# A change to a kernel

A Trainium2 kernel in raw Bass. Each change is traced through the code before it is run; then its result is given, and at the end why.

## The inputs

From the reference program:

~~~python
kernel_name = 'mk_xattn_ffn_d4_seqx_r8_e29c04'
~~~

The reference program's inputs, by name, type and shape:

~~~text
x: float32 [4, 512, 128]
ctx_1024: float32 [4, 77, 128]
mask_1x1xSxS2_fk1: float32 [1, 1, 512, 77]
mask_BxS2_bk1: bool [4, 77]
L0_xattn_Wq: float32 [128, 128]
L0_xattn_bq: float32 [128]
L0_xattn_Wk: float32 [128, 128]
L0_xattn_bk: float32 [128]
L0_xattn_Wv: float32 [128, 128]
L0_xattn_bv: float32 [128]
L0_xattn_Wo: float32 [128, 128]
L0_xattn_bo: float32 [128]
L0_ffn_gate_w: float32 [8, 128]
L0_ffn_w_up: float32 [8, 256, 128]
L0_ffn_w_down: float32 [8, 128, 256]
L0_ffn_expert_bias: float32 [8]
L1_xattn_Wq: float32 [128, 1024]
L1_xattn_Wkv: float32 [128, 2048]
L1_xattn_Wout: float32 [1024, 128]
L1_xattn_bout: float32 [128]
L1_ffn_gate_w: float32 [8, 128]
L1_ffn_gate_b: float32 [8]
L1_ffn_w1: float32 [8, 512, 128]
L1_ffn_b1: float32 [8, 512]
L1_ffn_w2: float32 [8, 128, 512]
L1_ffn_b2: float32 [8, 128]
L2_xattn_Wq: float32 [128, 1024]
L2_xattn_Wkv: float32 [128, 2048]
L2_xattn_Wo: float32 [1024, 128]
L2_xattn_bo: float32 [128]
L2_ffn_w1_w: float32 [512, 128]
L2_ffn_w1_s: float32 [512]
L2_ffn_w2_w: float32 [512, 128]
L2_ffn_w2_s: float32 [512]
L2_ffn_h1_w: float32 [512, 512]
L2_ffn_h1_s: float32 [512]
L2_ffn_h2_w: float32 [512, 512]
L2_ffn_h2_s: float32 [512]
L2_ffn_w3_w: float32 [128, 512]
L2_ffn_w3_s: float32 [128]
L3_xattn_Wq: float32 [128, 512]
L3_xattn_Wk: float32 [128, 512]
L3_xattn_Wv: float32 [128, 512]
L3_xattn_Wo: float32 [512, 128]
L3_xattn_bo: float32 [128]
L3_ffn_centroids: float32 [8, 128]
L3_ffn_w1: float32 [8, 128, 512]
L3_ffn_b1: float32 [8, 512]
L3_ffn_w2: float32 [8, 512, 128]
L3_ffn_b2: float32 [8, 128]
L3_ffn_gamma: float32 [8, 128]
L3_ffn_beta: float32 [8, 128]
~~~

## The kernel

This version passes the check below. Parts that the changes do not touch are left out, as marked.

~~~python
from contextlib import ExitStack
import numpy as np
import concourse.bass as bass
from concourse import mybir
F32 = mybir.dt.float32
F32R = mybir.dt.float32r
I32 = mybir.dt.int32
U32 = mybir.dt.uint32
U8 = mybir.dt.uint8
ALU = mybir.AluOpType
ACT = mybir.ActivationFunctionType
ET = mybir.EngineType
AX = mybir.AxisListType.X
P = 128
NT = 16
KEYS = 77
NB = 4
BK = NB * KEYS
NE = 8
EROWS = 2048 + P
SPARE = NE * EROWS
EPS = 1e-5
ROW = P + 4
VC = P + 16
TOK, FIRST, W0, W1 = P, P + 1, P + 2, P + 3
DUMP = 2 * 2048
YROWS = DUMP + 8 * P
HEADS = (16, 16, 16, 8)
ROUTED = (0, 1, 3)
TOPK = {0: 2, 1: 1, 3: 1}
HID = {0: 256, 1: 512, 3: 512}
BLOCKS = {0: 39, 1: 23, 3: 23}
GATE = {0: 0, 1: 1, 3: 2}
GROUPS = ([(0, 6), (6, 12), (12, 16)], [(0, 6), (6, 12), (12, 16)], [(0, 6), (6, 12), (12, 16)], [(0, 6), (6, 8)])
ON_DVE = (0, 6, 16, 6)
def spans(L):
    nt = -(-HEADS[L] * KEYS // P)
    return [list(range(0, 3)), *(list(range(q, min(q + 4, nt))) for q in range(3, nt, 4))]
def needs(L, q):
    last = min(P * spans(L)[q][-1] + P, HEADS[L] * KEYS) - 1
    return next(k for k, (_, h1) in enumerate(GROUPS[L]) if last < h1 * KEYS)
def part_of(L, part):
    return [0] if part == 0 else range(1, len(GROUPS[L]))
class Signal:
    def __init__(self, ctx, nc, name, events):
        self.sem = ctx.enter_context(nc.semaphore(name))
        self.value = {e: n + 1 for n, e in enumerate(events)}
        self.n = 0
    def at(self, *event):
        return self.sem, self.value[event]
    def up(self, *event):
        self.n += 1
        assert self.value[event] == self.n, (event, self.n)
        return self.sem
class Own:
    def __init__(self, ctx, nc, name):
        self.sem = ctx.enter_context(nc.semaphore(name))
        self.n = 0
    def at(self, n):
        return self.sem, n
    def up(self):
        self.n += 1
        return self.sem
class Transfers:
    def __init__(self, ctx, nc, name, events, ring):
        events = list(events)
        self.sems = [ctx.enter_context(nc.semaphore(f"{name}{k}")) for k in range(ring)]
        self.nth = {e: n for n, e in enumerate(events)}
        self.total = len(events)
    def at(self, *event):
        n = self.nth[event]
        return self.sems[n % len(self.sems)], 16 * (n // len(self.sems) + 1)
    def up(self, *event):
        return self.sems[self.nth[event] % len(self.sems)]
    def before(self, *event):
        n = self.nth[event]
        return self.sems[n % len(self.sems)], 16 * (n // len(self.sems))
    def ends(self):
        for k, s in enumerate(self.sems):
            n = len(range(k, self.total, len(self.sems)))
            if n:
                yield s, 16 * n
class Engine:
    def __init__(self, e):
        self.e, self.known = e, {}
    def wait_ge(self, sem, value):
        if value > self.known.get(id(sem), 0):
            self.known[id(sem)] = value
            self.e.wait_ge(sem, value)
def make_plan():
    plan = []
    sides = {}
    def put(*piece):
        plan.append(piece)
    def side(name, pieces):
        sides.setdefault(name, []).extend(pieces)
    def tick(n=1):
        for _ in range(n):
            for q in sides.values():
                if q and isinstance(q[0], int):
                    q[0] -= 1
                    if not q[0]:
                        q.pop(0)
                elif q:
                    plan.append(q.pop(0))
    def drain(*names):
        while any(sides.get(n) for n in (names or list(sides))):
            for n in names or list(sides):
                while sides.get(n) and isinstance(sides[n][0], int):
                    sides[n].pop(0)
                if sides.get(n):
                    plan.append(sides[n].pop(0))
    def norm_rows(u, L, g, near=(3, 9)):
        return [("ln", u, L, g, 0), ("ln", u, L, g, 1), ("ln", u, L, g, 2), near[0], ("ln", u, L, g, 3),
                ("ln", u, L, g, 4), ("ln", u, L, g, 5), ("ln", u, L, g, 6), ("ln", u, L, g, 7), near[1]]
    def backs(L, g):
        return [("back", L, g, c) for c in range(TOPK[L])]
    def combs(L, g):
        return [("comb", L, g, c) for c in range(TOPK[L])]
    def before(L, g):
        out = []
        if L in (1, 2):
            out += backs(L - 1, g) if g == 0 else [*backs(L - 1, g), 12]
            out += combs(L - 1, g)
        out += [*norm_rows("q", L, g), ("xt", "q", L, g)]
        if L == 0:
            out += [6, ("wq", g)]
        return out + ([("load", f"L{L + 1}k")] if g == 3 and L < 3 else [])
# ... lines 129 to 145 left out
    def keyside(L, v):
        out = []
        nh = HEADS[L]
        for q in range(nh // 8 + 1):
            if q < nh // 8:
                out.append(("prod", L, v, q))
            if q:
                out += [("fold", L, v, h) for h in range(8 * q - 8, 8 * q)]
        if v == 0:
            out += [("vwt", L, n, q) for n in range(NB) for q in range(len(spans(L)))]
        return out
    def live(s, *pieces):
        return [(*w[:-1], s - w[-1]) for w in pieces if 0 <= s - w[-1] < NT]
# ... lines 159 to 236 left out
        def until(*piece):
            if piece in rest:
                for p in rest[:rest.index(piece) + 1]:
                    put(*p)
                del rest[:rest.index(piece) + 1]
        def now(*pieces):
            for p in pieces:
                put(*p)
# ... lines 245 to 296 left out
    def woven(a, b):
        a, b = ([p for p in q if not isinstance(p, int)] for q in (a, b))
        n = 0
        for k, piece in enumerate(a):
            put(*piece)
            while n < len(b) * (k + 1) // len(a):
                put(*b[n])
                n += 1
        for piece in b[n:]:
            put(*piece)
    def values_and_rows(L):
        side_work = keyside(L, 0)
        vwt = [p for p in side_work if p[0] == "vwt"]
        norm = [p for p in norm_rows("q", L, 0) if not isinstance(p, int)]
        for piece in [*backs(L - 1, 0), *(p for p in side_work if p[0] != "vwt"), *combs(L - 1, 0), *norm[:2],
                      *vwt[:3], *norm[2:], *vwt[3:6], ("xt", "q", L, 0), *vwt[6:]]:
            put(*piece)
    def experts(L):
        nbk = BLOCKS[L]
        put("first", L)
        for s in range(nbk + 3):
            if s + 4 < nbk:
                put("block", L, s + 4)
            for d, what in enumerate(("X", "U", "H", "D")):
                if 0 <= s - d < nbk:
                    put(what, L, s - d)
# ... lines 323 to 328 left out
    def values(n):
        out = [("a0", n), 5] if n else []
        out += [("vbd", n), 6]
        for q in range(len(spans(0))):
            out += [("vw0", n, q), 3]
        return out
# ... lines 335 to 367 left out
    for piece in keyside(3, 0):
# ... lines 369 to 378 left out
def program(nc, D, O):
    with ExitStack() as ctx:
        body(nc, ctx, D, O)
def body(nc, ctx, D, O):
    plan = make_plan()
    def events(kind, *last):
        for k, *at in plan:
            if k == kind and (not last or at[-1] in last):
                yield tuple(at[:-1]) if last else tuple(at)
    def signal(name, *of):
        return Signal(ctx, nc, name, of[0] if len(of) == 1 and not isinstance(of[0], str) else events(*of))
    def ring(kinds, banks):
        turn = [p for p in plan if p[0] in kinds]
        return {p: banks[n % len(banks)] for n, p in enumerate(turn)}
    bank = [ctx.enter_context(nc.psum_tensor(f"bank{i}", [P, 512], F32))[:, :] for i in range(8)]
    nth_s = [p for p in plan if p[0] == "S"]
    bank_s = {p: n % (3 if p[1] == 0 else 4) for n, p in enumerate(nth_s)}
    bank_t = ring(("xt", "wq", "T", "Ot"), (4, 5))
    bank_k = ring(("k0", "v0", "fold", "vwt"), (0, 1, 2, 3))
    bank_x, bank_u, bank_h, bank_d = (ring((n,), b) for n, b in
                                      (("X", (6, 7)), ("U", (0, 1)), ("H", (2, 3)), ("D", (4, 5))))
    bank_f = ring(("mid",), (0, 1))
    bank_y = ring(("down",), (6, 7))
    OUT, MISC, SIDE = 6, 7, 3
    top = [-(-nc.sbuf_base // 64) * 64]
    def put(name, shape, dt=F32, at=None):
        n = int(np.prod(shape[1:])) * (1 if dt == U8 else 4)
        o = top[0] if at is None else at
        if at is None:
            top[0] += -(-n // 32) * 32
        t = nc.alloc_sbuf_tensor_at("s_" + name, shape, dt, offset=o)
        return t[tuple(slice(None) for _ in shape)]
# ... lines 411 to 430 left out
    gamT = put("gamT", [P, 8])
    betT = put("betT", [P, 8])
# ... lines 433 to 445 left out
    OH = put("OH", [P, 2, NT, 8])
    POS = put("POS", [P, NT, 8])
# ... lines 448 to 458 left out
    je = put("je", [P, 40], I32)
# ... lines 460 to 479 left out
    GM = put("GM", [P, 4, 512])
    VWf = put("VW", [P, NB * 10 * VC])
    VW = VWf[:, 0:NB * 10 * P].rearrange("p (n t c) -> p n t c", n=NB, c=P)
    VV = VWf.rearrange("p (n t c) -> p n t c", n=NB, c=VC)
    A = put("A", [P, NB, 16 * KEYS])
    at_s = top[0]
    S = [put(f"S{i}", [P, 16 * KEYS]) for i in range(3)]
    PT = [put(f"PT{i}", [P, 10, P]) for i in range(2)]
    xe = [put(f"xe{i}", [P, ROW]) for i in range(6)]
    xeT = [put(f"xeT{i}", [P, P]) for i in range(2)]
    yo = [put(f"yo{i}", [P, P]) for i in range(6)]
    Vbd = [put(f"Vbd{i}", [P, 16 * KEYS], at=at_m + 64 * KEYS * i) for i in range(2)]
    VWT = put("VWT", [P, NB, 16 * KEYS], at=at_s)
    hs, hT = ([put(f"h{n}{i}", [P, 512], at=at_s + 4096 * m + 2048 * i) for i in range(2)]
              for m, n in enumerate("sT"))
    at_f = at_k + 4 * 4 * 512
    fh, fl = ([put(f"f{n}{i}", [P, 4, 512], F32R, at=at_f + 16384 * i + 8192 * m) for i in range(3)]
              for m, n in enumerate("hl"))
    ff = [[put(f"ff{i}{m}", [P, 4, 512], at=at_f + 16384 * i + 8192 * m) for m in range(2)] for i in range(3)]
    ft = [put(f"ft{i}", [P, 512], at=at_f + 49152 + 2048 * i) for i in range(2)]
    f32t = [put(f"f32t{i}", [P, 512], at=at_f + 49152 + 4096 + 2048 * i) for i in range(4)]
    ob, oT = ([yb[k][:, i, :] for i in (0, 1)] for k in (0, 1))
    hh = put("hh", [P, 4096], F32R, at=at_m)
    hl = put("hl", [P, 4096], F32R, at=at_m + 16384)
    xf = [put(f"xf{i}", [P, 4, P], at=at_k + 2048 * i) for i in range(4)]
    up_w = {0: arena[:, 0:2048], 1: moe1, 3: moe1}
    down_w = {0: arena[:, 2048:4096], 1: moe2, 3: moe2}
    O1, O2, O5 = 0, 512, 5120
    xs, ys = {}, {}
    for L in ROUTED:
        xs[L] = nc.dram_tensor(f"xs_L{L}", [SPARE + P, ROW], F32, kind="Internal").ap()
        ys[L] = nc.dram_tensor(f"ys_L{L}", [YROWS, P], F32, kind="Internal").ap()
    def flat(ap):
        return ap.rearrange("p a b -> p (a b)")
    def rep(ap, n, at):
        v = ap.unsqueeze(at)
        shape = list(v.shape)
        shape[at] = n
        return v.broadcast_to(shape)
    def whole(t):
        return t[tuple(slice(None) for _ in t.shape)]
    LOADS = {
# ... lines 522 to 539 left out
    for L in (1, 2, 3):
# ... lines 541 to 543 left out
    load_sem = {name: ctx.enter_context(nc.semaphore("load_" + name)) for name in LOADS}
    def loaded(name):
        return load_sem[name], 16 * len(LOADS[name])
    def by_act(L, v):
        return v == 1 and L < 3
    def even_left(L, v, q):
        return prod_odd.at(L, v, q) if by_act(L, v) else prod_even.at(L, v, q)
    def on_dve_vwt(L, n, q):
        return (n * len(spans(L)) + q) % 2 == 1 if L == 3 else n == NB - 1
    k0_sum, v0_sum, vw0_sum = signal("k0_sum", "k0"), signal("v0_sum", "v0"), signal("vw0_sum", "vw0")
    prod_sum, fold_sum, vwt_sum = (signal(n + "_sum", n) for n in ("prod", "fold", "vwt"))
    xt_sum, wq_sum = signal("xt_sum", "xt"), signal("wq_sum", "wq")
    scores, turned, att_sum = signal("scores", "S"), signal("turned", "T"), signal("att_sum", "O")
    o_turned, wo_sum = signal("o_turned", "Ot"), signal("wo_sum", "Wo")
    gates, counted, tallied = signal("gates", "route", 0), signal("counted", "route", 9), signal("tallied", "sched", 0)
    x_sum, u_sum, h_sum, d_sum = (signal(n + "_sum", n) for n in ("X", "U", "H", "D"))
    gate_sum = signal("gate_sum", ((g, o, n) for k, *a in plan if k == "up" for g, o in [a] for n in (1, 2)))
    mid_sum, down_sum = signal("mid_sum", "mid"), signal("down_sum", "down")
    masks = signal("masks", "init")
    k0_key, a0_made = signal("k0_key", "k0"), signal("a0_made", "a0")
    prod_even = signal("prod_even", (a for a in events("prod") if not by_act(*a[:2])))
    fold_dve = signal("fold_dve", (a for a in events("fold") if a[1] == 0 and a[2] % 2 == 0))
# ... lines 566 to 576 left out
    tails = signal("tails", "sched", 2)
    block_row, block_expert = signal("block_row", "sched", 5), signal("block_expert", "sched", 6)
    cleared = signal("cleared", "sched", 7)
    tok_made = signal("tok_made", "tok")
    weighed = signal("weighed", "weigh", 2)
    tags = signal("tags", "X")
    x_back, u_back = signal("x_back", "X"), signal("u_back", (a for a in events("U") if a[0] != 0))
    y_made = signal("y_made", "D")
    comb = signal("comb", "comb")
    split_lo = signal("split_lo", "split")
    gated, low = signal("gated", "up"), signal("low", ((k, *a) for k, *a in plan if k == "up" or k == "mid" and a[0] == 0))
    scaled = signal("scaled", "down")
    ot_made = signal("ot_made", "Ot")
# ... lines 590 to 593 left out
    deviation = signal("deviation", "ln", 2)
    xhat = signal("xhat", (a[:3] for a in events("ln") if a[0] == "x" and a[3] == 7))
    xt_made, wq_made = signal("xt_made", "xt"), signal("wq_made", "wq")
    probs, pt_made = signal("probs", "E"), signal("pt_made", "T")
    sig_exp = signal("sig_exp", "sigm")
    hs_made, ht_made = signal("hs_made", (a for a in events("U") if a[0] == 0)), signal("ht_made", "H")
    split_hi = signal("split_hi", "split")
    gate_act = signal("gate_act", "up")
    high = signal("high", ((k, *a) for k, *a in plan if k == "up" or k == "mid" and a[0] == 0))
    mid_act = signal("mid_act", "mid")
    alpha_exp = signal("alpha_exp", (a[:2] for a in events("weigh") if a[0] == 3 and a[2] == 0))
    tok_sum = signal("tok_sum", "tok")
    filled, vbd_made = signal("filled", "init"), signal("vbd_made", "vbd")
# ... lines 607 to 618 left out
    for kind in ("xt", "S", "back", "X", "wq"):
        for n, at in enumerate(a for a in events(kind) if kind != "S" or a[2] == 0):
            use[kind, at] = n
    for n, at in enumerate(a for a in events("xt") if a[0] == "q"):
        use["xTq", at] = n
    for n, at in enumerate(a for a in events("xt") if a[0] == "r"):
# ... lines 625 to 627 left out
    use.update({("gate", a): n for n, a in enumerate(r_of)})
    tile = [(L, i) for L in range(4) for i in range(NT)]
    nth = {t: n for n, t in enumerate(tile)}
    y_of = list(events("back"))
    blocks = [(L, j) for L in ROUTED for j in range(BLOCKS[L])]
    block_n = {b: n for n, b in enumerate(blocks)}
    def xTq_of(L, g):
        return xTq[use["xTq", ("q", L, g)] % 2]
    def xTr_of(L, g):
        return xf[g] if L == 2 else xTr[use["gate", ("r", L, g)] % 2]
    def x_before(L, i):
        if L == 0:
            return loaded(f"x{i // 4}")
        if L == 3:
            return x_ffn.at(i)
        return comb.at(L - 1, i // 4, TOPK[L - 1] - 1)
    def key_ready(L, n):
        return a0_made.at(n) if L == 0 else fold_act.at(L, 1, HEADS[L] - 1)
    def s_left(L, i, k):
        if L in (0, 2):
            return moved.at(L, i, k)
        if GROUPS[L][k][0] < ON_DVE[L]:
            return shifted.at(L, i, k)
        return probs.at(L, i, k)
    def vwt_left(L, n, q):
        return vwt_dve.at(L, n, q) if on_dve_vwt(L, n, q) else vwt_act.at(L, n, q)
    def fold_left(L, v, h):
        return fold_act.at(L, v, h) if v == 1 or h % 2 else fold_dve.at(L, v, h)
    def value_ready(L, n):
        if L == 0:
            return [vw0_made.at(n, len(spans(0)) - 1)]
        nq = len(spans(L))
        return [vwt_left(L, n, q) for q in range(nq)]
    def tensor_program():
        pe = Engine(nc.tensor)
        empty = {}
        mm, turn = nc.tensor.matmul, nc.tensor.transpose
        expert = {}
        def free(b):
            if b in empty:
                pe.wait_ge(*empty[b])
        def expert_of(L, j):
            pe.wait_ge(*block_expert.at(L))
            expert[j] = nc.values_load(je[0:1, j:j + 1], engines=[ET.PE], min_val=0, max_val=NE - 1,
                                       skip_runtime_bounds_check_because="by construction")
        for piece in plan:
            kind, *at = piece
            if kind == "k0":
                b = bank_k[piece]
                pe.wait_ge(*loaded("k0"))
                mm(bank[b][:, 0:BK], wk[:, 0:P], ctxT, start=True, stop=True).then_inc(k0_sum.up(), 1)
                empty[b] = k0_key.at()
            elif kind == "v0":
                b = bank_k[piece]
                pe.wait_ge(*loaded("v0"))
                mm(bank[b][:, 0:BK], wv[:, 0:P], ctxT, start=True, stop=True).then_inc(v0_sum.up(), 1)
                empty[b] = v0_val.at()
            elif kind == "vw0":
# ... lines 686 to 792 left out
            elif kind == "Wo":
                i, = at
                pe.wait_ge(*ot_made.at(i))
                pe.wait_ge(*loaded("v0"))
                free(SIDE)
                mm(bank[SIDE][:, 0:P], oT[i % 2], wo[:, 0, :], start=True, stop=True).then_inc(wo_sum.up(i), 1)
                empty[SIDE] = x_att.at(0, i)
            elif kind == "route":
                L, g, st = at
                if st == 0:
                    pe.wait_ge(*xt_made.at("r", L, g))
                    pe.wait_ge(*loaded("const"))
                    free(MISC)
                    for t in range(4):
# ... lines 807 to 810 left out
                elif st == 9:
# ... lines 812 to 815 left out
                    mm(bank[MISC][:, 192:224], tri, asg, start=True, stop=False)
                    mm(bank[MISC][:, 192:224], ones, flat(Eb), start=False, stop=True).then_inc(counted.up(L, g), 1)
                    empty[MISC] = placed.at(L, g)
            elif kind == "tok":
                pe.wait_ge(*loaded("const"))
                pe.wait_ge(*filled.at())
                free(MISC)
                mm(bank[MISC][:, 0:1], tri, ones[:, 0:1], start=True, stop=True).then_inc(tok_sum.up(), 1)
                empty[MISC] = tok_made.at()
            elif kind == "sched":
                L, st = at
                if st == 0:
                    pe.wait_ge(*assigned.at(L, 3))
                    free(OUT)
                    mm(bank[OUT][:, 0:8], ones, Sg, start=True, stop=True).then_inc(tallied.up(L), 1)
                    empty[OUT] = tails.at(L)
            elif kind == "X":
                L, j = at
                b, n = bank_x[piece], block_n[L, j]
                pe.wait_ge(*block_in.at(L, j))
                free(b)
                turn(bank[b][:, 0:P], xe[n % 6][:, 0:P], ident).then_inc(x_sum.up(L, j), 1)
                empty[b] = x_back.at(L, j)
            elif kind == "U":
                L, j = at
                b, q, hid = bank_u[piece], j % 2, HID[L]
                expert_of(L, j)
                pe.wait_ge(*loaded(f"L{L}w"))
                pe.wait_ge(*x_back.at(L, j))
                free(b)
                mm(bank[b][:, 0:hid], xeT[q], up_w[L][:, bass.ds(expert[j] * hid, hid)],
                   start=True, stop=True).then_inc(u_sum.up(L, j), 1)
                empty[b] = (hs_made if L == 0 else u_back).at(L, j)
            elif kind == "H":
                L, j = at
                b, q = bank_h[piece], j % 2
                pe.wait_ge(*(hs_made if L == 0 else u_back).at(L, j))
                free(b)
                for t in range(HID[L] // P):
                    w = turn(bank[b][:, P * t:P * t + P], hs[q][:, P * t:P * t + P], ident)
                w.then_inc(h_sum.up(L, j), 1)
                empty[b] = ht_made.at(L, j)
            elif kind == "D":
                L, j = at
                b, q, hid = bank_d[piece], j % 2, HID[L]
                pe.wait_ge(*ht_made.at(L, j))
                free(b)
                for t in range(hid // P):
                    w = mm(bank[b][:, 0:P], hT[q][:, P * t:P * t + P], down_w[L][:, bass.ds(expert[j] * hid + P * t, P)],
                           start=t == 0, stop=t == hid // P - 1)
                w.then_inc(d_sum.up(L, j), 1)
                empty[b] = y_made.at(L, j)
            elif kind == "up":
                g, o = at
                pe.wait_ge(*xt_made.at("r", 2, g))
                pe.wait_ge(*loaded("L2w"))
                for n, off, b in ((1, O1, 2), (2, O2, 3)):
                    free(b)
                    mm(bank[b], arena[:, off + P * o:off + P * o + P], flat(xf[g]), start=True,
                       stop=True).then_inc(gate_sum.up(g, o, n), 1)
                    empty[b] = gate_act.at(g, o) if n == 1 else gated.at(g, o)
            elif kind == "mid":
# ... lines 878 to 901 left out
    def ffn_place(h, g):
        first = {0: (0, 1, 2), 1: (2, 0, 2), 2: (1, 2, 0), 3: (0, 1, 0)}
        return first[g][h]
    def ffn_free(h, g):
        return {(0, 2): mid_sum.at(1, 0, 3), (0, 3): mid_sum.at(1, 1, 3),
                (1, 1): mid_sum.at(0, 0, 3), (1, 2): down_sum.at(7), (1, 3): mid_sum.at(0, 2, 3),
                (2, 0): mid_sum.at(0, 1, 3), (2, 1): mid_sum.at(0, 1, 3),
                (2, 2): mid_sum.at(0, 3, 3), (2, 3): mid_sum.at(0, 3, 3)}.get((h, g))
    def vector_program():
# ... lines 911 to 913 left out
        after = {}
        def again():
            dve.wait_ge(*own.at(own.n))
        for piece in plan:
# ... lines 918 to 1196 left out
            elif kind == "sched":
# ... lines 1198 to 1219 left out
                elif st == 4:
                    again()
                    v.tensor_tensor(a, rep(ij, 8, 2), rep(first, nbk, 1), ALU.is_ge)
                    v.tensor_tensor(c, rep(ij, 8, 2), rep(cum, nbk, 1), ALU.is_lt)
                    v.tensor_scalar(tlf, first, -128.0, float(-SPARE), ALU.mult, ALU.add).then_inc(own.up(), 1)
                    again()
                    v.tensor_tensor(d, a, c, ALU.mult)
# ... lines 1227 to 1240 left out
                elif st == 6:
                    again()
                    v.tensor_copy(je[:, 0:nbk], jf[0][:, 0:nbk]).then_inc(block_expert.up(L), 1)
                else:
                    dve.wait_ge(*tallied.at(L))
                    dve.wait_ge(*placed.at(L, 3))
                    v.memset(Sg, 0.0).then_inc(cleared.up(L), 1)
            elif kind == "X":
                L, j = at
                n, b = block_n[L, j], bank_x[piece]
                dve.wait_ge(*x_sum.at(L, j))
                if j >= 2:
                    dve.wait_ge(*u_sum.at(L, j - 2))
                if L == 3:
                    after["expert", j] = expert_on_dve(dve, L, j)
                    dve.wait_ge(*loaded("const"))
                    e = after["expert", j]
                    v.tensor_scalar(xeT[j % 2], bank[b][:, 0:P], gamT[:, bass.ds(e, 1)], betT[:, bass.ds(e, 1)],
                                    ALU.mult, ALU.add).then_inc(x_back.up(L, j), 1)
                else:
                    v.tensor_copy(xeT[j % 2], bank[b][:, 0:P]).then_inc(x_back.up(L, j), 1)
                row, k = xe[n % 6], n % 8
                dve.wait_ge(*block_in.at(L, j))
                if n >= 8:
                    dve.wait_ge(*returned.at(*blocks[n - 8]))
                if L == 0:
                    v.tensor_scalar(sel[j % 2], row[:, FIRST:FIRST + 1], jf[0][:, j:j + 1], 2048.0, ALU.not_equal,
                                    ALU.mult).then_inc(own.up(), 1)
# ... lines 1269 to 1272 left out
                elif L == 1:
                    v.tensor_scalar(yi[k], row[:, TOK:TOK + 1], dump[:, k:k + 1], None,
                                    ALU.min).then_inc(tags.up(L, j), 1)
                else:
                    v.tensor_scalar(yi[k], row[:, TOK:TOK + 1], dump[:, k:k + 1], None, ALU.min)
                    v.tensor_copy(yw[k], row[:, W0:W0 + 1]).then_inc(tags.up(L, j), 1)
            elif kind == "U":
                L, j = at
                if L != 0:
                    dve.wait_ge(*u_sum.at(L, j))
                    if j >= 2:
                        dve.wait_ge(*h_sum.at(L, j - 2))
                    v.tensor_copy(hs[j % 2], bank[bank_u[piece]]).then_inc(u_back.up(L, j), 1)
            elif kind == "D":
                L, j = at
                dve.wait_ge(*d_sum.at(L, j))
                if j >= 6:
                    dve.wait_ge(*returned.at(L, j - 6))
                src = bank[bank_d[piece]][:, 0:P]
                k = block_n[L, j] % 8
                dve.wait_ge(*tags.at(L, j))
                if L == 0:
                    v.tensor_scalar(yo[j % 6], src, yw[k], None, ALU.mult).then_inc(y_made.up(L, j), 1)
                else:
                    e = after["expert", j] if L == 3 else expert_on_dve(dve, L, j)
                    dve.wait_ge(*loaded("L1b" if L == 1 else "L3b"))
                    w = v.tensor_tensor(yo[j % 6], src, b2bc[:, bass.ds(e * P, P)], ALU.add)
                    if L == 3:
                        w.then_inc(own.up(), 1)
                        again()
                        w = v.tensor_scalar(yo[j % 6], yo[j % 6], yw[k], None, ALU.mult)
# ... lines 1304 to 1349 left out
    ffn_part = [p for p in plan if p[0] == "up" or p[0] == "mid" and p[1] == 0]
    ffn_n = {p: n for n, p in enumerate(ffn_part)}
    def expert_on_dve(dve, L, j):
        dve.wait_ge(*block_expert.at(L))
        return nc.values_load(je[0:1, j:j + 1], engines=[ET.DVE], min_val=0, max_val=NE - 1,
                              skip_runtime_bounds_check_because="by construction")
    def gm_free(L, v):
        before = [a for a in events("fold")]
        at = before.index((L, v, 0))
        return fold_sum.at(*before[at - 1]) if at else vw0_sum.at(NB - 1, len(spans(0)) - 1)
    def att_sum_before(L):
        return att_sum.at(L - 1, NT - 1)
    def vwt_room(L):
        out = [turned.at(L - 1, NT - 1, len(spans(L - 1)) - 1), att_sum.at(L - 1, NT - 1)]
        if L - 1 in ROUTED:
            out.append(d_sum.at(L - 1, BLOCKS[L - 1] - 1))
        return out
    def s_room(L, i):
        out = []
        if (L, i) in nth and nth[L, i] >= 3:
            a, b = tile[nth[L, i] - 3]
            out.append(turned.at(a, b, len(spans(a)) - 1))
        if i < 3 and L:
            out.append(vwt_sum.at(L, NB - 1, len(spans(L)) - 1))
        return out
    def vw_parts(L, n, q, b):
        cols = HEADS[L] * KEYS
        ts = spans(L)[q]
        t0 = ts[0]
        full = [t for t in ts if P * t + P <= cols]
        if full:
            yield flat(VW[:, n, full[0]:full[-1] + 1, :]), b[:, P * (full[0] - t0):P * (full[-1] - t0) + P]
        for t in ts:
            if t not in full:
                m = cols - P * t
                yield VW[0:m, n, t, :], b[0:m, P * (t - t0):P * (t - t0) + P]
    def value_parts(n, q):
        ts, b = spans(0)[q], bank[MISC]
        full = [t for t in ts if P * t + P <= 16 * KEYS]
        yield (VV[:, n, full[0]:full[-1] + 1, 0:P],
               b[:, 0:P * len(full)].rearrange("p (t c) -> p t c", c=P))
        for t in ts[len(full):]:
            m = 16 * KEYS - P * t
            yield VV[0:m, n, t, 0:P], b[0:m, P * (t - ts[0]):P * (t - ts[0]) + P]
    def scalar_program():
        act = Engine(nc.scalar)
        a = nc.scalar.activation
        own = Own(ctx, nc, "own_act")
        nc.scalar.preload_act_table_set("natural_log_exp_and_others")
        for piece in plan:
            kind, *at = piece
            if kind == "load" and at[0] in ("hmask", "x1", "x3", "ident"):
                for dst, src in LOADS[at[0]]:
                    nc.scalar.dma_start(dst, src).then_inc(load_sem[at[0]], 16)
            elif kind == "v0":
                act.wait_ge(*v0_sum.at())
                act.wait_ge(*loaded("k0"))
                a(GM[:, 1, 0:BK], bank[bank_k[piece]][:, 0:BK], ACT.Identity,
                  bias=bcol[:, 2:3]).then_inc(v0_val.up(), 1)
            elif kind == "vw0":
                n, q = at
# ... lines 1411 to 1422 left out
            elif kind == "fold":
                L, v, h = at
                if v == 1 or h % 2:
                    act.wait_ge(*fold_sum.at(L, v, h))
                    if v == 1:
                        act.wait_ge(*scores.at(L - 1, NT - 1, len(GROUPS[L - 1]) - 1))
                    else:
                        for token in vwt_room(L):
                            act.wait_ge(*token)
                    a((VWT, A)[v][:, :, h * KEYS:(h + 1) * KEYS],
                      bank[bank_k[piece]][:, 0:BK].rearrange("p (n k) -> p n k", k=KEYS), ACT.Copy,
                      scale=(1.0, float(64 ** -0.5))[v]).then_inc(fold_act.up(L, v, h), 1)
            elif kind == "vwt":
                L, n, q = at
# ... lines 1437 to 1442 left out
            elif kind == "ln":
                u, L, g, st = at
                if st == 2:
                    act.wait_ge(*variance.at(u, L, g))
                    a(nv[u][1], nv[u][0], ACT.Ln).then_inc(own.up(), 1)
                    act.wait_ge(*own.at(own.n))
                    a(nv[u][2], nv[u][1], ACT.Exp, scale=-0.5).then_inc(deviation.up(u, L, g), 1)
                elif st == 7 and u == "x":
                    act.wait_ge(*scale_made.at(u, L, g))
# ... lines 1452 to 1484 left out
            elif kind == "E":
# ... lines 1486 to 1491 left out
                else:
                    act.wait_ge(*peaks.at(L, i, k))
                    for token in s_room(L, i):
                        act.wait_ge(*token)
                    src = S[s][:, c0:c1] if L == 0 else bank[bank_s["S", L, i, k]][:, 0:c1 - c0]
                    for h in range(h0, h1):
# ... lines 1498 to 1511 left out
            elif kind == "T":
                L, i, q = at
                k, C, b = nth[L, i] % 2, HEADS[L] * KEYS, bank[bank_t[piece]]
                act.wait_ge(*turned.at(L, i, q))
                if nth[L, i] >= 2:
                    act.wait_ge(*att_sum.at(*tile[nth[L, i] - 2]))
                if i < 2 and L:
                    act.wait_ge(*vwt_sum.at(L, NB - 1, len(spans(L)) - 1))
                t0 = spans(L)[q][0]
                full = [t for t in spans(L)[q] if P * t + P <= C]
# ... lines 1522 to 1529 left out
            elif kind == "sigm":
                L, g = at
                act.wait_ge(*gates.at(L, g))
                a(ra[0], bank[MISC][:, 128:160].rearrange("p (t e) -> p t e", e=8), ACT.Exp,
                  scale=-1.0).then_inc(sig_exp.up(L, g), 1)
            elif kind == "tail":
                L, e = at
                if e % 2:
                    zero_tail(act, nc.scalar, ET.Activation, L, e)
            elif kind == "U":
                L, j = at
                if L == 0:
                    act.wait_ge(*u_sum.at(L, j))
                    if j >= 2:
                        act.wait_ge(*h_sum.at(L, j - 2))
                    a(hs[j % 2][:, 0:256], bank[bank_u[piece]][:, 0:256], ACT.Relu).then_inc(hs_made.up(L, j), 1)
            elif kind == "H":
                L, j = at
                b, q = bank[bank_h[piece]], j % 2
                if L != 0:
                    act.wait_ge(*block_expert.at(L))
                    e = nc.values_load(je[0:1, j:j + 1], engines=[ET.Activation], min_val=0, max_val=NE - 1,
                                       skip_runtime_bounds_check_because="by construction")
                    act.wait_ge(*loaded("L1b" if L == 1 else "L3b"))
                act.wait_ge(*h_sum.at(L, j))
                if j >= 2:
                    act.wait_ge(*d_sum.at(L, j - 2))
                if L == 0:
                    w = a(hT[q][:, 0:256], b[:, 0:256], ACT.Square)
                else:
                    for t in range(4):
                        w = a(hT[q][:, P * t:P * t + P], b[:, P * t:P * t + P], ACT.Relu,
                              bias=b1T[:, bass.ds(e * 4 + t, 1)])
                w.then_inc(ht_made.up(L, j), 1)
            elif kind == "split":
                n, = at
                act.wait_ge(*loaded("L2w"))
                act.wait_ge(*d_sum.at(1, BLOCKS[1] - 1))
                a(hh[:, 512 * n:512 * n + 512], arena[:, 1024 + 512 * n:1536 + 512 * n],
                  ACT.Copy).then_inc(split_hi.up(n), 1)
            elif kind == "up":
                g, o = at
                n, place = ffn_n["up", g, o], ffn_place(0, g)
                act.wait_ge(*gate_sum.at(g, o, 1))
                act.wait_ge(*loaded("const"))
                act.wait_ge(*x_att.at(2, NT - 1))
                if ffn_n["up", g, o] and o >= 2:
                    act.wait_ge(*gated.at(g, o - 2))
                a(ft[o % 2], bank[2], ACT.Silu, scale=scol[:, 0, o:o + 1]).then_inc(gate_act.up(g, o), 1)
                act.wait_ge(*gated.at(g, o))
                if ffn_free(0, g):
                    act.wait_ge(*ffn_free(0, g))
                a(fh[place][:, o, :], f32t[n % 4], ACT.Copy).then_inc(high.up("up", g, o), 1)
            elif kind == "mid":
# ... lines 1584 to 1586 left out
                if h == 0:
                    n, place = ffn_n["mid", h, g, o], ffn_place(1, g)
                    act.wait_ge(*low.at(*ffn_part[n - 4]))
                    a(f32t[n % 4], b, ACT.Gelu, scale=scol[:, 2, o:o + 1]).then_inc(mid_act.up(h, g, o), 1)
                    act.wait_ge(*mid_act.at(h, g, o))
                    if ffn_free(1, g):
                        act.wait_ge(*ffn_free(1, g))
                    a(fh[place][:, o, :], f32t[n % 4], ACT.Copy).then_inc(high.up("mid", h, g, o), 1)
                else:
                    if ffn_free(2, g):
                        act.wait_ge(*ffn_free(2, g))
                    a(ff[ffn_place(2, g)][g % 2][:, o, :], b, ACT.Gelu,
                      scale=scol[:, 3, o:o + 1]).then_inc(mid_act.up(h, g, o), 1)
            elif kind == "tables":
                nc.scalar.preload_act_table_set("natural_log_exp_and_others")
            elif kind == "weigh":
                L, g, st = at
                if L == 3 and st == 0:
                    act.wait_ge(*assigned.at(3, g))
                    a(ysf[:, 0, :], wgt[:, 0, 4 * g:4 * g + 4], ACT.Exp, scale=-1.0).then_inc(alpha_exp.up(3, g), 1)
    def q_room(L, g):
        n = use["xTq", ("q", L, g)]
        a, b = q_of[n - 2][1:]
        return scores.at(a, 4 * b + 3, len(GROUPS[a]) - 1)
    def zero_tail(engine, e, et, L, k):
        engine.wait_ge(*tails.at(L))
        engine.wait_ge(*tok_made.at())
        v = nc.values_load(tl[0:1, k:k + 1], engines=[et], min_val=k * EROWS, max_val=k * EROWS + 2048,
                           skip_runtime_bounds_check_because="a count is at most 2048")
        if ROUTED.index(L):
            engine.wait_ge(*tail_zero.before(L, k))
        e.dma_start(xs[L][bass.ds(v, P), :], zero).then_inc(tail_zero.up(L, k), 16)
# ... lines 1619 to 1621 left out
        for piece in plan:
# ... lines 1623 to 1689 left out
    def sync_program():
# ... lines 1691 to 1693 left out
        def first_row(L, j):
            row[j] = nc.values_load(jr[0:1, j:j + 1], engines=[ET.SP], min_val=0, max_val=SPARE,
                                    skip_runtime_bounds_check_because="by construction")
        def block(L, j):
            n = block_n[L, j]
            if block_in.before(L, j)[1]:
                sp.wait_ge(*block_in.before(L, j))
            if n >= 6:
                sp.wait_ge(*x_sum.at(*blocks[n - 6]))
                sp.wait_ge(*tags.at(*blocks[n - 6]))
            q.dma_start(xe[n % 6], xs[L][bass.ds(row[j], P), :]).then_inc(block_in.up(L, j), 16)
        for piece in plan:
# ... lines 1706 to 1736 left out
            elif kind == "first":
                L, = at
# ... lines 1739 to 1776 left out
def kernel(**inputs):
# ... lines 1778 to 1781 left out
    I = {k: _np.asarray(v) for k, v in inputs.items()}
    def cols(w):
        k, n = w.shape
        return w.reshape(k // 128, 128, n).transpose(1, 0, 2)
    def flat(w):
        return w.reshape(w.shape[0], -1)
    def wide(v):
        return _np.broadcast_to(v.reshape(1, -1), (128, v.size))
    f4 = _np.float32
    A = {}
# ... lines 1792 to 1807 left out
    for L, o in (("L1", "Wout"), ("L2", "Wo")):
# ... lines 1809 to 1834 left out
    arrays, D = {}, {}
    for name, a in A.items():
        a = _np.ascontiguousarray(a)
        arrays["in_" + name] = a
        D[name] = nc.dram_tensor("in_" + name, a.shape, _mybir.dt.from_np(a.dtype), kind="ExternalInput").ap()
    out = nc.dram_tensor("out_0", (128, 16, 128), _mybir.dt.float32, kind="ExternalOutput").ap()
# ... lines 1841 to 1845 left out
~~~

## The check

Each version is built for the chip and then run in the instruction-level simulator with its race detector on. The run must end, and the outputs must be finite and agree with the reference within bounds. A version can fail by a data race, a semaphore race, a deadlock, NaN or inf, wrong values, a read of memory that it has not written, or a refusal by the build. The simulator fills memory that was never written with NaN and refuses most reads of bytes that still belong to an earlier tile.

## Change 1, to the kernel above

~~~diff
--- before.py
+++ after.py
@@ -395,8 +395,8 @@
     bank_s = {p: n % (3 if p[1] == 0 else 4) for n, p in enumerate(nth_s)}
     bank_t = ring(("xt", "wq", "T", "Ot"), (4, 5))
     bank_k = ring(("k0", "v0", "fold", "vwt"), (0, 1, 2, 3))
-    bank_x, bank_u, bank_h, bank_d = (ring((n,), b) for n, b in
-                                      (("X", (6, 7)), ("U", (0, 1)), ("H", (2, 3)), ("D", (4, 5))))
+    bank_x, bank_h, bank_d = (ring((n,), b) for n, b in (("X", (6, 7)), ("H", (2, 3)), ("D", (4, 5))))
+    bank_u = {p: p[2] % (2 if p[1] == 0 else 4) for p in plan if p[0] == "U"}
     bank_f = ring(("mid",), (0, 1))
     bank_y = ring(("down",), (6, 7))
     OUT, MISC, SIDE = 6, 7, 3
@@ -499,6 +499,7 @@
     ft = [put(f"ft{i}", [P, 512], at=at_f + 49152 + 2048 * i) for i in range(2)]
     f32t = [put(f"f32t{i}", [P, 512], at=at_f + 49152 + 4096 + 2048 * i) for i in range(4)]
     ob, oT = ([yb[k][:, i, :] for i in (0, 1)] for k in (0, 1))
+    wu = [hs[0], hs[1], put("wu2", [P, 512], at=at_s + 8192)]
     hh = put("hh", [P, 4096], F32R, at=at_m)
     hl = put("hl", [P, 4096], F32R, at=at_m + 16384)
     xf = [put(f"xf{i}", [P, 4, P], at=at_k + 2048 * i) for i in range(4)]
@@ -556,7 +557,8 @@
     scores, turned, att_sum = signal("scores", "S"), signal("turned", "T"), signal("att_sum", "O")
     o_turned, wo_sum = signal("o_turned", "Ot"), signal("wo_sum", "Wo")
     gates, counted, tallied = signal("gates", "route", 0), signal("counted", "route", 9), signal("tallied", "sched", 0)
-    x_sum, u_sum, h_sum, d_sum = (signal(n + "_sum", n) for n in ("X", "U", "H", "D"))
+    x_sum, u_sum, d_sum = (signal(n + "_sum", n) for n in ("X", "U", "D"))
+    h_sum = signal("h_sum", (a for a in events("H") if a[0] == 0))
     gate_sum = signal("gate_sum", ((g, o, n) for k, *a in plan if k == "up" for g, o in [a] for n in (1, 2)))
     mid_sum, down_sum = signal("mid_sum", "mid"), signal("down_sum", "down")
     masks = signal("masks", "init")
@@ -580,7 +582,8 @@
     tok_made = signal("tok_made", "tok")
     weighed = signal("weighed", "weigh", 2)
     tags = signal("tags", "X")
-    x_back, u_back = signal("x_back", "X"), signal("u_back", (a for a in events("U") if a[0] != 0))
+    x_back = signal("x_back", (a for a in events("X") if a[0] != 3))
+    up_made = signal("up_made", (a for a in events("X") if a[0] != 0))
     y_made = signal("y_made", "D")
     comb = signal("comb", "comb")
     split_lo = signal("split_lo", "split")
@@ -597,6 +600,7 @@
     probs, pt_made = signal("probs", "E"), signal("pt_made", "T")
     sig_exp = signal("sig_exp", "sigm")
     hs_made, ht_made = signal("hs_made", (a for a in events("U") if a[0] == 0)), signal("ht_made", "H")
+    x_scaled = signal("x_scaled", (a for a in events("X") if a[0] == 3))
     split_hi = signal("split_hi", "split")
     gate_act = signal("gate_act", "up")
     high = signal("high", ((k, *a) for k, *a in plan if k == "up" or k == "mid" and a[0] == 0))
@@ -631,6 +635,8 @@
     y_of = list(events("back"))
     blocks = [(L, j) for L in ROUTED for j in range(BLOCKS[L])]
     block_n = {b: n for n, b in enumerate(blocks)}
+    def x_turned(L, j):
+        return (x_scaled if L == 3 else x_back).at(L, j)
     def xTq_of(L, g):
         return xTq[use["xTq", ("q", L, g)] % 2]
     def xTr_of(L, g):
@@ -835,21 +841,29 @@
                 pe.wait_ge(*block_in.at(L, j))
                 free(b)
                 turn(bank[b][:, 0:P], xe[n % 6][:, 0:P], ident).then_inc(x_sum.up(L, j), 1)
-                empty[b] = x_back.at(L, j)
+                empty[b] = x_turned(L, j)
             elif kind == "U":
                 L, j = at
                 b, q, hid = bank_u[piece], j % 2, HID[L]
                 expert_of(L, j)
-                pe.wait_ge(*loaded(f"L{L}w"))
-                pe.wait_ge(*x_back.at(L, j))
+                pe.wait_ge(*x_turned(L, j))
                 free(b)
-                mm(bank[b][:, 0:hid], xeT[q], up_w[L][:, bass.ds(expert[j] * hid, hid)],
-                   start=True, stop=True).then_inc(u_sum.up(L, j), 1)
-                empty[b] = (hs_made if L == 0 else u_back).at(L, j)
-            elif kind == "H":
+                if L == 0:
+                    pe.wait_ge(*loaded("L0w"))
+                    mm(bank[b][:, 0:hid], xeT[q], up_w[L][:, bass.ds(expert[j] * hid, hid)],
+                       start=True, stop=True).then_inc(u_sum.up(L, j), 1)
+                    empty[b] = hs_made.at(L, j)
+                else:
+                    pe.wait_ge(*up_made.at(L, j))
+                    for t in range(4):
+                        w = mm(bank[b][:, P * t:P * t + P], wu[j % 3][:, P * t:P * t + P], xeT[q],
+                               start=True, stop=True)
+                    w.then_inc(u_sum.up(L, j), 1)
+                    empty[b] = ht_made.at(L, j)
+            elif kind == "H" and at[0] == 0:
                 L, j = at
                 b, q = bank_h[piece], j % 2
-                pe.wait_ge(*(hs_made if L == 0 else u_back).at(L, j))
+                pe.wait_ge(*hs_made.at(L, j))
                 free(b)
                 for t in range(HID[L] // P):
                     w = turn(bank[b][:, P * t:P * t + P], hs[q][:, P * t:P * t + P], ident)
@@ -859,6 +873,8 @@
                 L, j = at
                 b, q, hid = bank_d[piece], j % 2, HID[L]
                 pe.wait_ge(*ht_made.at(L, j))
+                if L != 0:
+                    pe.wait_ge(*loaded(f"L{L}w"))
                 free(b)
                 for t in range(hid // P):
                     w = mm(bank[b][:, 0:P], hT[q][:, P * t:P * t + P], down_w[L][:, bass.ds(expert[j] * hid + P * t, P)],
@@ -1245,20 +1261,21 @@
                     dve.wait_ge(*tallied.at(L))
                     dve.wait_ge(*placed.at(L, 3))
                     v.memset(Sg, 0.0).then_inc(cleared.up(L), 1)
+            elif kind == "first" and at[0] != 0:
+                L, = at
+                for token in vwt_room(L + 1):
+                    dve.wait_ge(*token)
+                after["expert", 0] = up_weights(dve, L, 0)
             elif kind == "X":
                 L, j = at
                 n, b = block_n[L, j], bank_x[piece]
-                dve.wait_ge(*x_sum.at(L, j))
-                if j >= 2:
-                    dve.wait_ge(*u_sum.at(L, j - 2))
-                if L == 3:
-                    after["expert", j] = expert_on_dve(dve, L, j)
-                    dve.wait_ge(*loaded("const"))
-                    e = after["expert", j]
-                    v.tensor_scalar(xeT[j % 2], bank[b][:, 0:P], gamT[:, bass.ds(e, 1)], betT[:, bass.ds(e, 1)],
-                                    ALU.mult, ALU.add).then_inc(x_back.up(L, j), 1)
-                else:
+                if L != 3:
+                    dve.wait_ge(*x_sum.at(L, j))
+                    if j >= 2:
+                        dve.wait_ge(*u_sum.at(L, j - 2))
                     v.tensor_copy(xeT[j % 2], bank[b][:, 0:P]).then_inc(x_back.up(L, j), 1)
+                if L != 0 and j + 1 < BLOCKS[L]:
+                    after["expert", j + 1] = up_weights(dve, L, j + 1)
                 row, k = xe[n % 6], n % 8
                 dve.wait_ge(*block_in.at(L, j))
                 if n >= 8:
@@ -1276,13 +1293,6 @@
                 else:
                     v.tensor_scalar(yi[k], row[:, TOK:TOK + 1], dump[:, k:k + 1], None, ALU.min)
                     v.tensor_copy(yw[k], row[:, W0:W0 + 1]).then_inc(tags.up(L, j), 1)
-            elif kind == "U":
-                L, j = at
-                if L != 0:
-                    dve.wait_ge(*u_sum.at(L, j))
-                    if j >= 2:
-                        dve.wait_ge(*h_sum.at(L, j - 2))
-                    v.tensor_copy(hs[j % 2], bank[bank_u[piece]]).then_inc(u_back.up(L, j), 1)
             elif kind == "D":
                 L, j = at
                 dve.wait_ge(*d_sum.at(L, j))
@@ -1294,7 +1304,7 @@
                 if L == 0:
                     v.tensor_scalar(yo[j % 6], src, yw[k], None, ALU.mult).then_inc(y_made.up(L, j), 1)
                 else:
-                    e = after["expert", j] if L == 3 else expert_on_dve(dve, L, j)
+                    e = after["expert", j]
                     dve.wait_ge(*loaded("L1b" if L == 1 else "L3b"))
                     w = v.tensor_tensor(yo[j % 6], src, b2bc[:, bass.ds(e * P, P)], ALU.add)
                     if L == 3:
@@ -1353,6 +1363,13 @@
         dve.wait_ge(*block_expert.at(L))
         return nc.values_load(je[0:1, j:j + 1], engines=[ET.DVE], min_val=0, max_val=NE - 1,
                               skip_runtime_bounds_check_because="by construction")
+    def up_weights(dve, L, j):
+        e = expert_on_dve(dve, L, j)
+        dve.wait_ge(*loaded(f"L{L}w"))
+        if j >= 3:
+            dve.wait_ge(*u_sum.at(L, j - 3))
+        nc.vector.tensor_copy(wu[j % 3], up_w[L][:, bass.ds(e * 512, 512)]).then_inc(up_made.up(L, j), 1)
+        return e
     def gm_free(L, v):
         before = [a for a in events("fold")]
         at = before.index((L, v, 0))
@@ -1395,6 +1412,11 @@
         act = Engine(nc.scalar)
         a = nc.scalar.activation
         own = Own(ctx, nc, "own_act")
+        expert = {}
+        def expert_on_act(L, j):
+            act.wait_ge(*block_expert.at(L))
+            return nc.values_load(je[0:1, j:j + 1], engines=[ET.Activation], min_val=0, max_val=NE - 1,
+                                  skip_runtime_bounds_check_because="by construction")
         nc.scalar.preload_act_table_set("natural_log_exp_and_others")
         for piece in plan:
             kind, *at = piece
@@ -1536,6 +1558,15 @@
                 L, e = at
                 if e % 2:
                     zero_tail(act, nc.scalar, ET.Activation, L, e)
+            elif kind == "X" and at[0] == 3:
+                L, j = at
+                expert[j] = expert_on_act(L, j)
+                act.wait_ge(*loaded("const"))
+                act.wait_ge(*x_sum.at(L, j))
+                if j >= 2:
+                    act.wait_ge(*u_sum.at(L, j - 2))
+                a(xeT[j % 2], bank[bank_x[piece]][:, 0:P], ACT.Identity, bias=betT[:, bass.ds(expert[j], 1)],
+                  scale=gamT[:, bass.ds(expert[j], 1)]).then_inc(x_scaled.up(L, j), 1)
             elif kind == "U":
                 L, j = at
                 if L == 0:
@@ -1545,13 +1576,11 @@
                     a(hs[j % 2][:, 0:256], bank[bank_u[piece]][:, 0:256], ACT.Relu).then_inc(hs_made.up(L, j), 1)
             elif kind == "H":
                 L, j = at
-                b, q = bank[bank_h[piece]], j % 2
+                b, q = bank[bank_h[piece] if L == 0 else bank_u["U", L, j]], j % 2
                 if L != 0:
-                    act.wait_ge(*block_expert.at(L))
-                    e = nc.values_load(je[0:1, j:j + 1], engines=[ET.Activation], min_val=0, max_val=NE - 1,
-                                       skip_runtime_bounds_check_because="by construction")
+                    e = expert[j] if L == 3 else expert_on_act(L, j)
                     act.wait_ge(*loaded("L1b" if L == 1 else "L3b"))
-                act.wait_ge(*h_sum.at(L, j))
+                act.wait_ge(*(h_sum if L == 0 else u_sum).at(L, j))
                 if j >= 2:
                     act.wait_ge(*d_sum.at(L, j - 2))
                 if L == 0:
~~~

### Trace

1. The hunks in order.
 - Banks: `bank_u` becomes `p[2] % (2 if p[1] == 0 else 4)`, so banks 0-1 at L=0 and 0-3 at L=1 and 3. `bank_x`, `bank_h`, `bank_d` are unchanged.
 - `wu` is three [128,512] tiles: `hs[0]`, `hs[1]` and a new `wu2` at `at_s + 8192`.
 - Signals: `h_sum` keeps L=0 only, `x_back` drops L=3, `u_back` goes, `up_made` (L≠0) and `x_scaled` (L=3) arrive. `x_turned` selects `x_scaled` or `x_back`.
 - PE: `U` at L≠0 does four matmuls with `wu[j % 3]` stationary and `xeT[q]` moving. `H` runs on PE only at L=0. `D` takes the wait on `loaded(f"L{L}w")`.
 - DVE: a new `first` branch at L≠0; `X` skips L=3 scaling and copies weights for j+1; the `U` branch goes; `D` takes `after["expert", j]`.
 - Helper `up_weights`: loads the expert number, waits, copies 512 columns into `wu`.
 - ACT: `expert_on_act`; a new `X` branch at L=3; `H` reads the U bank at L≠0.

2. Arithmetic of the new `U`. A matmul gives lhsT.T @ rhs. With `wu[:, 128t:128t+128]` stationary and `xeT` [feature, token] moving, chunk t is [hidden, token], which is what the earlier matmul followed by a transpose gave. Four outputs of 128 columns fill one 512-column bank. Each has `start=True`, and the Trainium skill's PSUM page says that clears bits, not data; nothing accumulates across chunks, so the earlier chunks survive.

3. PSUM reuse at L=1. U j=0,1,2,3 go to banks 0,1,2,3, and j=4 returns to bank 0. `free(b)` waits on `empty[b] = ht_made.at(L, j)`, so j=4 waits for ht_made(1,0), attached to the last ACT read of that bank. Bank 2 at j=2 waits on whatever `empty[2]` last recorded. The middle trip j=11 uses bank 3 and waits for ht_made(1,7). The last, j=22, uses bank 2 and waits for ht_made(1,18). The order is covered.

4. `wu` reuse. j=3 writes `wu[0]` after `u_sum.at(L, 0)`, through `if j >= 3: dve.wait_ge(*u_sum.at(L, j - 3))`. That copy is issued in DVE's `X` for j=2. In the plan, step 2 puts X 2, then U 1; U 0 was put in step 1. PE therefore reaches U 0 without needing `up_made` 3. No cycle arises here. For the last copy, j=22 in X 21 waits for U 19, put in step 20, also earlier.

5. Counts of `up_made`. Its events are X at L≠0 in order: (1,0) is 1 through (1,22) at 23, then (3,0) at 24. The copies are issued with j=0 from `first`, then j+1 from `X` j, so the `up` order is the same and the assert holds. `x_scaled` rises in ACT plan order from (3,0). `h_sum` is raised and read only at L=0 in the printed lines.

6. Placement of `wu2`. `hs` covers 0-4095 past `at_s`, `hT` 4096-8191, `wu2` 8192-10239. `S` has three tiles of 4928 bytes, so `wu2` overlaps `S[1]` and `S[2]`, and `VWT` (19712 bytes) too. The question is whether attention at the same layer has finished with those bytes before a weight copy. The new `first` branch is meant to settle that, through `for token in vwt_room(L + 1)`.

7. Expand `vwt_room(L + 1)` for L=1, that is, `vwt_room(2)`. It starts with `turned.at(1, 15, ...)` and `att_sum.at(1, 15)`, which close the overlap with `S` and `PT`. Then `if L - 1 in ROUTED: out.append(d_sum.at(L - 1, BLOCKS[L - 1] - 1))`. Inside the function the argument is 2, so L-1 is 1, and 1 is in `ROUTED = (0, 1, 3)`. The third token is `d_sum.at(1, 22)`. With 39 `D` events at L=0 ahead of 23 at L=1, its value is 62.

8. Is that count reachable while DVE stands there? `experts(L)` does `put("first", L)` before its loop of X, U, H, D. DVE walks `plan` in order, so it meets ("first", 1) before ("X", 1, 0). It waits for d_sum 62, while L=0 can bring d_sum only to 39. `Engine.wait_ge` skips only values already known, so 62 is emitted.

9. Follow the other engines. PE U(1,0) waits on `x_turned(1, 0)`, which is `x_back.at(1, 0)`, raised by DVE's `tensor_copy` in ("X", 1, 0), after the blocked wait. It also waits on `up_made.at(1, 0)`, raised by `up_weights(dve, L, 0)`, in the same blocked branch. ACT H(1,0) waits on `u_sum.at(1, 0)`; D(1,0) on PE waits on `ht_made.at(1, 0)`. So d_sum never passes 39. DVE waits for the last D of the layer and that D waits on DVE: a closed cycle, independent of timing.

10. Does an earlier `first` branch divert the piece? The DVE branches 918-1196 are left out, but the added `elif kind == "first" and at[0] != 0` is there to be reached, and the later `D` needs `after["expert", 0]`, which it sets. At L=3 the same holds: `vwt_room(4)` appends `d_sum.at(3, 22)`.

11. Remaining places. ACT `X` at L=3 uses [128,1] bias and scale operands, legal by the ScalarE page of the Trainium skill. `bank_h` entries for L≠0 are unused and harmless. The removed DVE `U` wait on h_sum(j-2) protected `hs` from the transposes; `wu` now has its u_sum wait instead. Lines naming `u_back` in left-out code cannot be checked.

12. Weighing. The banks, the arithmetic and the counts close. The certain fault is the `first` wait on the layer's own last `d_sum`, met at the start of the L=1 expert phase on every schedule. No earlier wrong read was found. The forecast is a deadlock.

Verdict before the run: it deadlocks (chance of passing: 3 in 100).

### Result

The version deadlocked.

~~~text
DeadlockException: Deadlock detected!
simulate(): machine quiescent with 5 timeline(s) still parked — deadlock:
  Core 0: DVE waits for PE, PE waits for DVE.
  Core 0: DVE is stuck at I-8684 (EventSemaphore, just before kernel.py:1364): D_sum (Sem140) is 39 and must be >= 62. PE I-3112 (Matmult, kernel.py:880) would add 1, but comes 27 instructions after I-3055, where PE is stuck; 45 more instructions would add to it.
  Core 0: PE is stuck at I-3055 (EventSemaphore, just before kernel.py:859): x_back (Sem170) is 39 and must be >= 40. DVE I-8697 (TensorCopy, kernel.py:1276) would add 1, but comes 4 instructions after I-8684, where DVE is stuck; 22 more instructions would add to it.
  Core 0: SP is stuck at I-18247 (FusedRegOps, just before kernel.py:1733): tags (Sem169) is 39 and must be >= 40. DVE I-8709 (TensorScalarPtr, kernel.py:1291) would add 1, but comes 8 instructions after I-8684, where DVE is stuck; 45 more instructions would add to it.
  Core 0: PL is stuck at I-15734 (EventSemaphore, just before kernel.py:1712): y_made (Sem172) is 39 and must be >= 40. DVE I-8758 (TensorTensor, kernel.py:1309) would add 1, but comes 30 instructions after I-8684, where DVE is stuck; 45 more instructions would add to it.
  Core 0: ACT is stuck at I-17983 (FusedRegOps, just before kernel.py:1590): U_sum (Sem139) is 39 and must be >= 40. PE I-3059 (Matmult, kernel.py:859) would add 1, but comes 4 instructions after I-3055, where PE is stuck; 45 more instructions would add to it.
~~~

## Trying a fix

Steps 7 and 8 of the trace already found it: DVE stuck with D_sum at 39 of 62 is the third token of `vwt_room(L + 1)`; PE's x_back, 39 of 40, follows in step 9. The repair keeps only the two attention tokens, for both layers.

~~~diff
--- before.py
+++ after.py
@@ -1264,6 +1264,6 @@
             elif kind == "first" and at[0] != 0:
                 L, = at
-                for token in vwt_room(L + 1):
-                    dve.wait_ge(*token)
+                dve.wait_ge(*turned.at(L, NT - 1, len(spans(L)) - 1))
+                dve.wait_ge(*att_sum.at(L, NT - 1))
                 after["expert", 0] = up_weights(dve, L, 0)
             elif kind == "X":
~~~

Both remaining tokens come from attention of the same layer, likely before `first` in PE's plan, and they end its reads of `S` under `wu`. The later `vwt_room` still waits for the last `D` before `VWT` is rewritten. No count or space changes. The risk is a hidden fault: left-out pieces woven into `experts` that share banks 0 to 3, or a left-out line whose wait no longer fits the new engines. Chance of passing: 80 in 100.

The patched version passed the check.

The pass confirms that the cycle is gone; L=3 ran through the same lines. The patched version was not run on a chip. It keeps the whole change but orders more than needed: `turned` alone ends the reads of `S` under `wu`, while `att_sum` is there for `PT`, which `wu` does not overlap. By the printed offsets the `att_sum` wait could go. The forecast's plan order and woven pieces were guesses at left-out lines.

## Why change 1 failed

The deciding rule is that an engine runs its stream in order and its wait blocks what follows; it is seen in the message, whose counts of 39 and 62 are those that the code gives. Before the change, the first write of `hs` in a layer waited for `u_sum` of block 0, which PE raises behind its earlier transposes. The cycle lies in the semaphore program itself, so a chip would hang as well (not run).

The trace in hindsight. The verdict before the run was right, and steps 7 to 9 decided it. Step 11 holds: the u_sum wait covers each reuse of a `wu` tile, from j = 3 on; for j = 0 to 2 the tile holds no earlier copy of the layer, and those copies rest on the wait in the `first` branch, which precedes them in DVE order. Step 7 goes wrong where it says that the two tokens "close the overlap with `S` and `PT`": three `S` tiles of 4928 bytes put `PT` 14784 bytes past `at_s`, while `wu` ends at 10239. Step 10 rests on left-out DVE branches; the wait I-8684 shows that the added branch is reached. The L=3 cycle was never met in the failing run, which stops at L=1; the patched version removes its wait too. The doubt over unseen `u_back` names is settled: the version built and ran.

To carry over. When a wait helper written for one place is reused at another, expand every token it returns and check that none of the increments it counts depends, directly or through other engines, on work that the waiting engine does only after the wait.
